# Reordered start-up stage (identity load, softplus, first convolution tiles) and a later slot for the last early expert step

A Trainium2 kernel in raw Bass, reviewed for correctness before it was run.

## The reference

~~~python
import numpy as np
import jax
import jax.numpy as jnp
def _softmax(x, axis=-1):
    return jax.nn.softmax(x, axis=axis)
def _gelu(x):
    return jax.nn.gelu(x, approximate=True)
def _silu(x):
    return jax.nn.silu(x)
def _sigmoid(x):
    return jax.nn.sigmoid(x)
def _layernorm(x, axis=-1, eps=1e-05):
    m = jnp.mean(x, axis=axis, keepdims=True)
    v = jnp.var(x, axis=axis, keepdims=True)
    return (x - m) / jnp.sqrt(v + eps)
def _scatter_add(tgt, idx, src, axis=0):
    return tgt.at[idx].add(src)
def _segment_sum(src, seg, n):
    return jax.ops.segment_sum(src, seg, n)
kernel_name = 'mk_sandwich_d1_jaxref_r8_5f4898'
def setup_inputs(seed: int=0):
    np.random.seed(seed)
    _w = jnp.asarray
    def _L0_attn_setup():
        import jax, jax.numpy as jnp
        import numpy as np
        H, P, G, N, K, CS = (64, 64, 8, 128, 4, 32)
        HID = 256
        INTER = H * P
        CONV_D = INTER + 2 * G * N
        PROJ = INTER + CONV_D + H
        EPS = 1e-05
        key = jax.random.key(seed)
        ks = jax.random.split(key, 4)
        B_, L_ = (2, 256)
        return {'hidden_states': jax.random.normal(ks[0], (B_, L_, HID), jnp.float32), 'in_proj_w': jax.random.normal(ks[1], (PROJ, HID), jnp.float32) * 0.02, 'conv_w': jax.random.normal(ks[2], (CONV_D, K), jnp.float32) * 0.2, 'conv_b': jnp.zeros((CONV_D,), jnp.float32), 'dt_bias': jnp.ones((H,), jnp.float32), 'A_log': jnp.log(jnp.arange(1, H + 1, dtype=jnp.float32)), 'D': jnp.ones((H,), jnp.float32), 'norm_w': jnp.ones((INTER,), jnp.float32), 'out_proj_w': jax.random.normal(ks[3], (HID, INTER), jnp.float32) * 0.02}
    _L0_attn_in = _L0_attn_setup()
    def _L0_ffn_setup():
        import jax, jax.numpy as jnp
        import numpy as np
        B, T, C = (2, 128, 256)
        E, TOPK = (8, 2)
        F_MOE = 176
        F_SHARED = 704
        key = jax.random.key(seed)
        ks = jax.random.split(key, 9)
        s = 0.02
        return {'x': jax.random.normal(ks[0], (B, T, C), dtype=jnp.float32), 'gate_w': jax.random.normal(ks[1], (E, C), dtype=jnp.float32) * s, 'expert_fc1': jax.random.normal(ks[2], (E, F_MOE, C), dtype=jnp.float32) * s, 'expert_fc2': jax.random.normal(ks[3], (E, F_MOE, C), dtype=jnp.float32) * s, 'expert_proj': jax.random.normal(ks[4], (E, C, F_MOE), dtype=jnp.float32) * s, 'shared_fc1': jax.random.normal(ks[5], (F_SHARED, C), dtype=jnp.float32) * s, 'shared_fc2': jax.random.normal(ks[6], (F_SHARED, C), dtype=jnp.float32) * s, 'shared_proj': jax.random.normal(ks[7], (C, F_SHARED), dtype=jnp.float32) * s, 'shared_gate_w': jax.random.normal(ks[8], (1, C), dtype=jnp.float32) * s}
    _L0_ffn_in = _L0_ffn_setup()
    _d = {'L0_attn_hidden_states': _L0_attn_in['hidden_states'], 'L0_attn_in_proj_w': _L0_attn_in['in_proj_w'], 'L0_attn_conv_w': _L0_attn_in['conv_w'], 'L0_attn_conv_b': _L0_attn_in['conv_b'], 'L0_attn_dt_bias': _L0_attn_in['dt_bias'], 'L0_attn_A_log': _L0_attn_in['A_log'], 'L0_attn_D': _L0_attn_in['D'], 'L0_attn_norm_w': _L0_attn_in['norm_w'], 'L0_attn_out_proj_w': _L0_attn_in['out_proj_w'], 'L0_ffn_gate_w': _L0_ffn_in['gate_w'], 'L0_ffn_expert_fc1': _L0_ffn_in['expert_fc1'], 'L0_ffn_expert_fc2': _L0_ffn_in['expert_fc2'], 'L0_ffn_expert_proj': _L0_ffn_in['expert_proj'], 'L0_ffn_shared_fc1': _L0_ffn_in['shared_fc1'], 'L0_ffn_shared_fc2': _L0_ffn_in['shared_fc2'], 'L0_ffn_shared_proj': _L0_ffn_in['shared_proj'], 'L0_ffn_shared_gate_w': _L0_ffn_in['shared_gate_w']}
    _x0 = _d['L0_attn_hidden_states']
    _d['L0_attn_hidden_states'] = jax.random.normal(jax.random.fold_in(jax.random.key(seed), 1), (8, 256, 256), dtype=_x0.dtype)
    del _x0
    return _d
def reference(L0_attn_hidden_states, L0_attn_in_proj_w, L0_attn_conv_w, L0_attn_conv_b, L0_attn_dt_bias, L0_attn_A_log, L0_attn_D, L0_attn_norm_w, L0_attn_out_proj_w, L0_ffn_gate_w, L0_ffn_expert_fc1, L0_ffn_expert_fc2, L0_ffn_expert_proj, L0_ffn_shared_fc1, L0_ffn_shared_fc2, L0_ffn_shared_proj, L0_ffn_shared_gate_w):
    def _L0_attn_ref(hidden_states, in_proj_w, conv_w, conv_b, dt_bias, A_log, D, norm_w, out_proj_w):
        import jax, jax.numpy as jnp
        import numpy as np
        H, P, G, N, K, CS = (64, 64, 8, 128, 4, 32)
        HID = 256
        INTER = H * P
        CONV_D = INTER + 2 * G * N
        PROJ = INTER + CONV_D + H
        EPS = 1e-05
        b, l, _ = hidden_states.shape
        r = H // G
        zxbcdt = hidden_states @ in_proj_w.T
        z = zxbcdt[..., :INTER]
        xBC = zxbcdt[..., INTER:INTER + CONV_D]
        dt = zxbcdt[..., INTER + CONV_D:]
        xp = jnp.pad(xBC, ((0, 0), (K - 1, 0), (0, 0)))
        conv = conv_b
        for i in range(K):
            conv = conv + conv_w[:, i] * xp[:, i:i + l, :]
        xBC = jax.nn.silu(conv)
        x = xBC[..., :INTER]
        Bm = xBC[..., INTER:INTER + G * N]
        Cm = xBC[..., INTER + G * N:]
        dt = jax.nn.softplus(dt + dt_bias)
        A = -jnp.exp(A_log)
        nc = l // CS
        x_c = x.reshape(b, nc, CS, G, r, P)
        dt_c = dt.reshape(b, nc, CS, G, r)
        B_c = Bm.reshape(b, nc, CS, G, N)
        C_c = Cm.reshape(b, nc, CS, G, N)
        dA = dt_c * A.reshape(G, r)
        dA_cs = jnp.cumsum(dA, axis=2)
        diff = dA_cs[:, :, :, None] - dA_cs[:, :, None]
        mask = jnp.tril(jnp.ones((CS, CS), bool))[None, None, :, :, None, None]
        Lmat = jnp.exp(jnp.where(mask, diff, -jnp.inf))
        CB = jnp.einsum('bzign,bzjgn->bzijg', C_c, B_c)
        M = CB[..., None] * Lmat * dt_c[:, :, None]
        Y_diag = jnp.einsum('bzijgr,bzjgrp->bzigrp', M, x_c)
        w = jnp.exp(dA_cs[:, :, -1:] - dA_cs) * dt_c
        states = jnp.einsum('bzjgn,bzjgr,bzjgrp->bzgrpn', B_c, w, x_c)
        chunk_decay = jnp.exp(dA_cs[:, :, -1])
        def step(S, inp):
            d, s = inp
            return (d[..., None, None] * S + s, S)
        init = jnp.zeros((b, G, r, P, N), x.dtype)
        _, prev = jax.lax.scan(step, init, (jnp.moveaxis(chunk_decay, 1, 0), jnp.moveaxis(states, 1, 0)))
        prev = jnp.moveaxis(prev, 0, 1)
        Y_off = jnp.einsum('bzign,bzgrpn->bzigrp', C_c, prev) * jnp.exp(dA_cs)[..., None]
        Y = (Y_diag + Y_off).reshape(b, l, H, P) + D[:, None] * x.reshape(b, l, H, P)
        y = Y.reshape(b, l, INTER)
        var = jnp.mean(y * y, axis=-1, keepdims=True)
        y = norm_w * (y * jax.lax.rsqrt(var + EPS)) * jax.nn.silu(z)
        return y @ out_proj_w.T
    def _L0_ffn_ref(x, gate_w, expert_fc1, expert_fc2, expert_proj, shared_fc1, shared_fc2, shared_proj, shared_gate_w):
        import jax, jax.numpy as jnp
        import numpy as np
        B, T, C = (2, 128, 256)
        E, TOPK = (8, 2)
        F_MOE = 176
        F_SHARED = 704
        b, t, c = x.shape
        xf = x.reshape(-1, c)
        n = xf.shape[0]
        router = xf @ gate_w.T
        probs = jax.nn.softmax(router.astype(jnp.float32), axis=1).astype(x.dtype)
        top_p, top_i = jax.lax.top_k(probs, TOPK)
        combine = jnp.zeros((n, E), dtype=x.dtype).at[jnp.arange(n)[:, None], top_i].set(top_p)
        h1 = jnp.einsum('nc,efc->enf', xf, expert_fc1)
        h2 = jnp.einsum('nc,efc->enf', xf, expert_fc2)
        h = jax.nn.silu(h1) * h2
        out_e = jnp.einsum('enf,ecf->enc', h, expert_proj)
        y = jnp.einsum('ne,enc->nc', combine, out_e)
        s1 = xf @ shared_fc1.T
        s2 = xf @ shared_fc2.T
        shared = jax.nn.silu(s1) * s2 @ shared_proj.T
        y = y + jax.nn.sigmoid(xf @ shared_gate_w.T) * shared
        return y.reshape(b, t, c)
    x = L0_attn_hidden_states
    x = x + _layernorm(_L0_attn_ref(_layernorm(x, axis=-1), L0_attn_in_proj_w, L0_attn_conv_w, L0_attn_conv_b, L0_attn_dt_bias, L0_attn_A_log, L0_attn_D, L0_attn_norm_w, L0_attn_out_proj_w), axis=-1)
    x = x + _layernorm(_L0_ffn_ref(_layernorm(x, axis=-1), L0_ffn_gate_w, L0_ffn_expert_fc1, L0_ffn_expert_fc2, L0_ffn_expert_proj, L0_ffn_shared_fc1, L0_ffn_shared_fc2, L0_ffn_shared_proj, L0_ffn_shared_gate_w), axis=-1)
    return x
_drawn_inputs = setup_inputs
def setup_inputs(seed=0):
    import zlib
    import numpy as np
    out = dict(_drawn_inputs(seed))
    spreads = {'L0_attn_conv_b': (0.0, 0.1),
     'L0_attn_dt_bias': (1.0, 0.6),
     'L0_attn_D': (1.0, 0.2),
     'L0_attn_norm_w': (1.0, 0.2)}
    factors = {'L0_attn_A_log': 8.0}
    for name, (base, spread) in spreads.items():
        noise = np.random.default_rng([zlib.crc32(name.encode()), seed]).standard_normal(out[name].shape)
        drawn = base * np.exp(spread * noise) if base else spread * noise
        out[name] = jnp.asarray(drawn.astype(out[name].dtype))
    for name, factor in factors.items():
        out[name] = (out[name] * factor).astype(out[name].dtype)
    return out
~~~

## The kernel before

This version passed the check below.

Parts that the change does not touch are left out, as marked.

~~~python
import concourse.bass as bass
from concourse import mybir
from contextlib import ExitStack
def mamba_moe_sandwich_kernel(nc, x_d, wx_d, wz_d, wo_d, par_d, wdt_d, dtb_d, alog_d,
                              wf_d, wg_d, sq_const_d, mask_d, tie_d, l_const_d, r_const_d, f_hot_d, out_d):
    fp32, f32r, bf16 = mybir.dt.float32, mybir.dt.float32r, mybir.dt.bfloat16
    ALU = mybir.AluOpType
    ACT = mybir.ActivationFunctionType
    AX = mybir.AxisListType
    NBATCH, SEQ, HID = 8, 256, 256
    TOK = NBATCH * SEQ
    TILES = TOK // 128
    KH = HID // 128
    GROUPS, HPG, P = 8, 8, 64
    HEADS = GROUPS * HPG
    CT = HPG * P // 128
    CONVT = CT + 2
    TAPS = 4
    PAIRS = NBATCH // 2
    UT = 2 * SEQ
    PARTS = 3
    LROWS = PARTS * HPG
    SUMS = LROWS + PARTS
    DROWS = SUMS + 64
    INTER = HEADS * P
    E, ROUTES = 8, 9
    FT = 17
    CROWS = PARTS * ROUTES
    CHUNKS = TOK // UT
    EPS = 1e-5
    NPAR = CONVT * TAPS + CONVT + CT + CT
    PA = CONVT * TAPS + CONVT
    XBANK = (0, 1, 0, 7, 0, 1)
    ZBANK = (7, 1, 7, 1)
    BLK = 3
    BORDER = (0, 2, 1)
    outer = ExitStack()
    with outer:
        def sem(name):
            return outer.enter_context(nc.semaphore(name))
# ... lines 41 to 44 left out
        cs_parts = nc.dram_tensor("cs_parts", (GROUPS, LROWS, NBATCH * BLK * 128), bf16, kind="Internal").ap()
        def make_sb(stack):
            return lambda name, shape, dt: stack.enter_context(nc.sbuf_tensor(name, shape, dt))
        sb = make_sb(outer)
        PS = outer.enter_context(nc.psum_tensor("PS", [128, 8, 512], fp32))
# ... lines 50 to 56 left out
        XWORDS, MWORDS = CT * UT, BLK * HPG * 128
# ... lines 58 to 83 left out
        BC = sb("BC", [128, 2, 2, UT], fp32)
        mask = sb("mask", [128, BLK * 128], fp32)
        L = sb("L", [DROWS, 2, 2, BLK * 128], bf16)
        R = sb("R", [DROWS, 2, 2, 2, HPG, 64], bf16)
# ... lines 88 to 91 left out
        sb = make_sb(s0)
        umask = sb("umask", [128, 128], fp32)
        sufmask = sb("sufmask", [128, 128], fp32)
        wdt_raw = sb("wdt_raw", [128, KH, HEADS], fp32)
        wdt_hi = sb("wdt_hi", [128, KH, HEADS], f32r)
        wdt_lo = sb("wdt_lo", [128, KH, HEADS], f32r)
        dtb = sb("dtb", [128, HEADS], fp32)
        alog = sb("alog", [128, HEADS], fp32)
        expA = sb("expA", [128, HEADS], fp32)
        st0 = sb("st0", [128, TILES, 6], fp32)
        mv0 = sb("mv0", [128, TILES, 2], fp32)
# ... lines 103 to 109 left out
        CSN = NBATCH // 2 * BLK * 128
        csr = [shared[:, XWORDS + CSN * i:XWORDS + CSN * i + CSN] for i in range(2)]
        l_const = sb("l_const", [DROWS, 2 * BLK * 128], fp32)
        r_const = sb("r_const", [DROWS, HPG * 64], fp32)
        csp = [sb(f"csp{i}", [128, CSN], bf16) for i in range(PARTS)]
        x_v = outT[:, :, :].rearrange("p k t -> p (k t)").rearrange("p (t c) -> p t c", c=HID)
        xd_v = x_d.rearrange("(t p) c -> p t c", p=128)
        s_x0 = [sem(f"s0_x{i}") for i in range(4)]
        s_c0 = sem("s0_const_in")
        s_par = sem("params_in")
        s_raw = sem("weights_in")
        s_stat = sem("s0_stat")
        s_sqrt = sem("s0_sqrt")
        s_rstd = sem("s0_rstd")
        s_xn = sem("s0_xn")
        s_xt = sem("s0_xt")
        s_hi0 = sem("s0_hi")
        s_lo0 = sem("s0_lo")
        s_wdt = sem("s0_wdt")
        s_dtp = sem("s0_dt_psum")
        s_v = sem("s0_softplus_dve")
        s_a = sem("s0_softplus_act")
        s_cs = sem("s0_cs_psum")
        s_p = sem("s0_parts_act")
# ... lines 134 to 138 left out
        QT = TILES // 4
# ... lines 140 to 144 left out
        wx_hi_done, wz_hi_done, wo_hi_done, wo_scaled = sem("wx_hi_done"), sem("wz_hi_done"), sem("wo_hi_done"), sem("wo_scaled")
        cbm_done, conv_done, tap_link, m_done = sem("cb_masked"), sem("conv_done"), sem("tap_link"), sem("m_done")
        y_done, xdt_done, oacc_done = sem("y_done"), sem("xdt_done"), sem("proj_added")
        pa_done, pd_done = sem("conv_params_ready"), sem("skip_params_ready")
# ... lines 149 to 157 left out
        BANKV = (5, 5, 5, 7)
# ... lines 159 to 210 left out
        LASTO = (6, 7)
        PT = PS[:, 4, :]
        PO = PS[:, 6, :]
        PY = PS[:, 5, :].rearrange("p (c t) -> p c t", c=2)
        PD = PS[:, 2:4, :]
        def load_lr(sp, g, q, b, bt):
            need(sp, d_done, BLK * (bt - 2) + BLK)
            n = 2 * q + b
            src = cs_parts[g, :, BLK * 128 * n:BLK * 128 * n + BLK * 128]
            sp.dma_start(L[0:LROWS, b, :, :], src.unsqueeze(1).to_broadcast([LROWS, 2, BLK * 128])).then_inc(l_in[b], 16)
            rows = src.rearrange("(p h) t -> p h t", h=HPG)
            for c in range(2):
# ... lines 223 to 225 left out
        def in_proj(pe, bank, whi, wlo, c0, q, s):
# ... lines 227 to 232 left out
            mm.then_inc(s, 1)
        def conv_in(pe, g, q, v, k, free):
            need(pe, *free)
            pe.wait_ge(wx_lo_done, CONVT * g + k + 1)
            in_proj(pe, XBANK[k], wx_hi, wx_lo, 128 * k, q, a_done)
        def tap3(act, g, v, k):
            n = CONVT * v + k
            act.wait_ge(a_done, n + 1)
            act.wait_ge(pa_done, g + 1)
            need(act, xs_done, n - 2)
            act.activation(acc[:, k % 3, :], PS[:, XBANK[k], :], ACT.Identity,
                           scale=par_a[:, TAPS * k + TAPS - 1:TAPS * k + TAPS],
                           bias=par_a[:, TAPS * CONVT + k:TAPS * CONVT + k + 1]).then_inc(t0_done, 1)
        def conv_silu(act, vp, v, k):
            act.wait_ge(conv_done, CONVT * v + k + 1)
            if k < 2:
                need(act, cb_done, 2 * v - 2)
                dst = BC[:, vp, k, :]
            else:
                need(act, y_done, 4 * v - 5 + (k - 2) // 2)
                dst = xT[vp][:, k - 2, :]
            act.activation(dst, acc[:, k % 3, :], ACT.Silu).then_inc(xs_done, 1)
        def split_x_hi(act, g, k):
            act.wait_ge(s_raw, 48 * g + 16)
            need(act, a_done, CONVT * PAIRS * g - CONVT + k + 1)
            act.activation(wx_hi[:, :, 128 * k:128 * k + 128], wraw_x[:, :, 128 * k:128 * k + 128],
                           ACT.Copy).then_inc(wx_hi_done, 1)
        def split_z_hi(act, g, ct):
            act.wait_ge(s_raw, 48 * g + 32)
            need(act, z_done, CT * PAIRS * g - CT + ct + 1)
            act.activation(wz_hi[:, :, 128 * ct:128 * ct + 128], wraw_z[:, :, 128 * ct:128 * ct + 128],
                           ACT.Copy).then_inc(wz_hi_done, 1)
        def conv(dve, g, v, k, s):
            n = CONVT * v + k
            if s == 1:
                dve.wait_ge(t0_done, n + 1)
                dve.wait_ge(pa_done, g + 1)
            else:
                dve.wait_ge(tap_link, 2 * n + s - 1)
            src = PS[:, XBANK[k], :].rearrange("p (b t) -> p b t", b=2)
            dst = acc[:, k % 3, :].rearrange("p (b t) -> p b t", b=2)
            dve.scalar_tensor_tensor(dst[:, :, s:SEQ], src[:, :, 0:SEQ - s],
                                     par_a[:, TAPS * k + TAPS - 1 - s:TAPS * k + TAPS - s],
                                     dst[:, :, s:SEQ], ALU.mult, ALU.add)\
               .then_inc(conv_done if s == TAPS - 1 else tap_link, 1)
        def conv_params(dve, g):
            dve.wait_ge(s_par, 16 * g + 16)
            need(dve, t0_done, CONVT * PAIRS * g)
            need(dve, conv_done, CONVT * PAIRS * g)
            dve.tensor_copy(par_a[:, :], praw[:, 0:PA]).then_inc(pa_done, 1)
        def split_x_lo(pool, g, k):
            pool.wait_ge(wx_hi_done, CONVT * g + k + 1)
            n = slice(128 * k, 128 * k + 128)
            pool.tensor_tensor(wx_lo[:, :, n], wraw_x[:, :, n], wx_hi[:, :, n].bitcast(fp32),
                               ALU.subtract).then_inc(wx_lo_done, 1)
        def split_z_lo(pool, g, ct):
            pool.wait_ge(wz_hi_done, CT * g + ct + 1)
            n = slice(128 * ct, 128 * ct + 128)
            pool.tensor_tensor(wz_lo[:, :, n], wraw_z[:, :, n], wz_hi[:, :, n].bitcast(fp32),
                               ALU.subtract).then_inc(wz_lo_done, 1)
        with nc.Block() as block:
            @block.sync
            def _(sp):
                for i in range(4):
                    sp.dma_start(x_v[:, QT * i:QT * i + QT, :], xd_v[:, QT * i:QT * i + QT, :]).then_inc(s_x0[i], 16)
                for dst, src in ((ident, sq_const_d[:, 0:128]), (umask, sq_const_d[:, 128:256]),
                                 (sufmask, sq_const_d[:, 256:384]), (mask, mask_d), (dtb, dtb_d),
                                 (alog, alog_d), (l_const, l_const_d), (r_const, r_const_d)):
                    sp.dma_start(dst[:, :], src).then_inc(s_c0, 16)
                sp.dma_start(wdt_raw[:, :, :], wdt_d.rearrange("p (k n) -> p k n", k=KH)).then_inc(s_c0, 16)
                sp.dma_start(praw[:, :], par_d[0, :, :]).then_inc(s_par, 16)
                sp.dma_start(wraw[:, :], wx_d[0, :, :]).then_inc(s_raw, 16)
                sp.wait_ge(wx_lo_done, CONVT)
                sp.dma_start(wraw[:, 0:KH * CT * 128], wz_d[0, :, :]).then_inc(s_raw, 16)
                for i in range(PARTS):
                    sp.wait_ge(s_p, i + 1)
                    for hf in range(2):
                        sp.dma_start(cs_parts[:, HPG * i:HPG * i + HPG, CSN * hf:CSN * hf + CSN],
                                     csp[i][HEADS * hf:HEADS * hf + HEADS, :]).then_inc(s_scr, 16)
                sp.wait_ge(s_scr, 16 * PARTS * 2)
                sp.wait_ge(s_ms, 9)
                load_lr(sp, 0, 0, 0, 0)
                load_lr(sp, 0, 0, 1, 1)
            @block.gpsimd
            def _(pool):
                pool.memset(epsc[:, :], EPS).then_inc(s_ms, 1)
                pool.memset(ones[:, :], 1.0).then_inc(s_ms, 1)
                pool.memset(ssq[:, :], 0.0).then_inc(s_ms, 1)
                pool.wait_ge(s_c0, 16 * 9)
                def constant_rows(b):
                    pool.tensor_copy(L[:, b, :, :], l_const[:, :].rearrange("p (s n) -> p s n", s=2)).then_inc(s_ms, 1)
                    for c in range(2):
                        pool.tensor_copy(R[:, b, c, :, :, :].rearrange("p s h i -> p s (h i)"),
                                         r_const[:, :].unsqueeze(1).to_broadcast([DROWS, 2, HPG * 64])).then_inc(s_ms, 1)
                constant_rows(0)
                for k in range(CONVT):
                    split_x_lo(pool, 0, k)
                constant_rows(1)
# ... lines 331 to 335 left out
            def _(dve):
# ... lines 337 to 372 left out
                dve.tensor_tensor(wdt_lo[:, :, :], wdt_raw[:, :, :], wdt_hi[:, :, :].bitcast(fp32),
                                  ALU.subtract).then_inc(s_wdt, 1)
                for i in range(1, 4):
                    low(i)
                conv_params(dve, 0)
                per_head = lambda v: v.rearrange("p (t h) -> p t h", h=HEADS)
                dve.wait_ge(s_dtt, 1)
                dve.tensor_tensor(per_head(dt_v), PS[:, 2:4, :].rearrange("p b (t h) -> p (b t) h", h=HEADS),
                                  dtb[:, :].unsqueeze(1).to_broadcast([128, TILES, HEADS]), ALU.add).then_inc(s_v, 1)
                dve.wait_ge(s_a, 2)
                dve.tensor_scalar(dt_w, dt_e, 1.0, None, ALU.add).then_inc(s_v, 1)
                dve.wait_ge(s_v, 2)
                dve.scalar_tensor_tensor(dt_r[:, :], dt_w, -1.0, dt_e, ALU.add, ALU.subtract).then_inc(s_v, 1)
                dve.wait_ge(s_a, 4)
                dve.wait_ge(s_v, 3)
                dve.tensor_tensor(dt_r[:, :], dt_r[:, :], dt_e, ALU.mult).then_inc(s_v, 1)
                dve.wait_ge(s_v, 4)
                dve.tensor_tensor(dt_l, dt_l, dt_r[:, :], ALU.subtract).then_inc(s_v, 1)
                dve.wait_ge(s_v, 5)
                dt_flat = dt_sb[:, :, :, :].rearrange("p t g h -> p (t g h)")
                dve.scalar_tensor_tensor(dt_flat, dt_v, 0.0, dt_l, ALU.max, ALU.add).then_inc(s_v, 1)
                dve.wait_ge(s_v, 6)
                dve.wait_ge(s_a, 5)
                dve.scalar_tensor_tensor(per_head(dt_r[:, :]), per_head(dt_flat), -1.0,
                                         expA[:, :].unsqueeze(1).to_broadcast([128, TILES, HEADS]),
                                         ALU.mult, ALU.mult).then_inc(s_v, 1)
                by_seq = lambda v: v[:, :].rearrange("p (b n) -> p b n", n=BLK * 128)
                for k in range(CONVT):
                    if 0 < k < PARTS:
                        i = k - 1
                        src = PS[:, 2:6, 0:BLK * 128] if i == 0 else by_seq(csr[0])
                        dve.wait_ge(s_p, i + 1)
                        dve.tensor_tensor(by_seq(csr[i]), src, by_seq(csp[i]), ALU.subtract).then_inc(s_r, 1)
                    for s in range(1, TAPS):
                        conv(dve, 0, 0, k, s)
            @block.scalar
            def _(act):
                act.wait_ge(s_ms, 1)
                for i in range(4):
                    act.wait_ge(s_stat, 2 * i + 2)
                    act.activation(std0[:, QT * i:QT * i + QT], mv0[:, QT * i:QT * i + QT, 1], ACT.Sqrt,
                                   bias=epsc[:, 0:1]).then_inc(s_sqrt, 1)
                act.wait_ge(s_c0, 16 * 9)
                act.activation(wdt_hi[:, :, :], wdt_raw[:, :, :], ACT.Copy).then_inc(s_wdt, 1)
                for n in range(4 * KH):
                    i, k = n // KH, n % KH
                    act.wait_ge(s_xt, n + 1)
                    act.activation(xnT_hi[:, k, 512 * i:512 * i + 512], PS[:, n, :], ACT.Copy).then_inc(s_hi0, 1)
                for i in range(4):
                    act.wait_ge(s_dtp, i + 1)
                    act.activation(dtT[:, 512 * i:512 * i + 512], PS[0:HEADS, 2 + i, :], ACT.Copy).then_inc(s_dtT, 1)
                for k in range(CONVT):
                    split_x_hi(act, 0, k)
                act.wait_ge(s_v, 1)
                act.activation(dt_e, dt_v, ACT.Abs).then_inc(s_a, 1)
                act.wait_ge(s_a, 1)
                act.activation(dt_e, dt_e, ACT.Exp, scale=-1.0).then_inc(s_a, 1)
                act.wait_ge(s_v, 2)
                act.activation(dt_l, dt_w, ACT.Ln).then_inc(s_a, 1)
                act.wait_ge(s_a, 3)
                act.wait_ge(s_v, 3)
                act.activation(dt_e, dt_l, ACT.Exp, scale=-1.0).then_inc(s_a, 1)
                act.activation(expA[:, :], alog[:, :], ACT.Exp).then_inc(s_a, 1)
                tap3(act, 0, 0, 0)
                tap3(act, 0, 0, 1)
                for ct in range(CT):
                    split_z_hi(act, 0, ct)
                def part(i):
                    if i == 0:
                        act.wait_ge(s_cs, 1)
                        act.activation(csp[0][:, :].rearrange("p (b n) -> p b n", n=BLK * 128),
                                       PS[:, 2:6, 0:BLK * 128], ACT.Copy).then_inc(s_p, 1)
                    else:
                        act.wait_ge(s_r, i)
                        act.activation(csp[i][:, :], csr[i - 1][:, :], ACT.Copy).then_inc(s_p, 1)
                part(0)
                part(1)
                tap3(act, 0, 0, 2)
                part(2)
                conv_silu(act, 0, 0, 0)
                tap3(act, 0, 0, 3)
                for k in range(1, CONVT):
                    conv_silu(act, 0, 0, k)
                    if k + 3 < CONVT:
                        tap3(act, 0, 0, k + 3)
            @block.tensor
            def _(pe):
                pe.wait_ge(s_c0, 16 * 9)
                for i in range(4):
                    pe.wait_ge(s_xn, i + 1)
                    for k in range(KH):
                        for t in range(QT):
                            mm = pe.transpose(PS[:, KH * i + k, 128 * t:128 * t + 128],
                                              xn[:, QT * i + t, 128 * k:128 * k + 128], ident[:, :])
                        mm.then_inc(s_xt, 1)
                pe.wait_ge(s_wdt, 2)
                for i in range(4):
# ... lines 470 to 474 left out
                                           start=(n == 0), stop=(n == 3 * KH - 1))
                            n += 1
                    mm.then_inc(s_dtp, 1)
                for t in range(TILES):
                    if t % QT == 0:
                        pe.wait_ge(s_dtT, max(t // QT + 1, 2))
                    mm = pe.transpose(PS[:, 2 + t // 8, HEADS * (t % 8):HEADS * (t % 8) + HEADS],
                                      dtT[:, 128 * t:128 * t + 128], ident[0:HEADS, 0:HEADS])
                mm.then_inc(s_dtt, 1)
                conv_in(pe, 0, 0, 0, 0, (conv_done, 0))
                conv_in(pe, 0, 0, 0, 1, (conv_done, 0))
                pe.wait_ge(s_v, 7)
                for b in range(NBATCH):
                    hf, bb = b // 4, b % 4
                    for blk, (c, m) in enumerate(((0, umask), (0, sufmask), (1, umask))):
                        t = 2 * b + c
                        mm = pe.matmul(PS[HEADS * hf:HEADS * hf + HEADS, 2 + bb, 128 * blk:128 * blk + 128],
                                       dt_r[:, HEADS * t:HEADS * t + HEADS], m[:, :], start=True, stop=True)
                mm.then_inc(s_cs, 1)
                for k in range(2, CONVT):
                    conv_in(pe, 0, 0, 0, k, (conv_done, (0, 0, 1, 0, 3, 2)[k]))
        s0.close()
        sb = make_sb(mamba)
        par_d_sb = sb("par_d_sb", [128, CT], fp32)
        xdt = sb("xdt", [128, 2, 2, HPG, P], fp32)
        M = [shared[:, XWORDS:].rearrange("p (k h i) -> p k h i", k=BLK, h=HPG),
             sb("M", [128, BLK, HPG, 128], fp32)]
        cbm = sb("cbm", [128, BLK * 128], fp32)
        sz = sb("sz", [128, CT, UT], fp32)
        y = sb("y", [128, 2, 2, SEQ], fp32)
# ... lines 505 to 513 left out
        with nc.Block() as block:
            @block.sync
            def _(sp):
                def body(g, last):
                    for q in range(PAIRS):
# ... lines 519 to 522 left out
                        for b in range(2):
                            if not (last and q == PAIRS - 1):
                                nq = (q + 1) % PAIRS
                                load_lr(sp, g + 1 if q == PAIRS - 1 else g, nq, b, 2 * u + b + 2)
                            if last:
                                continue
                            if q == 1 and b == 0:
                                sp.wait_ge(wo_lo_done, CT * (g + 1))
                                sp.wait_ge(pd_done, g + 1)
                                sp.dma_start(praw[:, :], par_d[g + 1, :, :]).then_inc(s_par, 16)
                                sp.dma_start(wraw[:, :], wx_d[g + 1, :, :]).then_inc(s_raw, 16)
                            if q == 3 and b == 0:
                                sp.wait_ge(wx_lo_done, CONVT * (g + 2))
                                sp.dma_start(wraw[:, 0:KH * CT * 128], wz_d[g + 1, :, :]).then_inc(s_raw, 16)
                groups(sp, body)
# ... lines 538 to 545 left out
            def _(pe):
# ... lines 547 to 550 left out
                def c_by_b(u, up, b, bt):
                    pe.wait_ge(xs_done, CONVT * u + 2)
                    if b == 0:
                        need(pe, oacc_done, KH * (u - 1))
# ... lines 555 to 571 left out
                def turn_x(u, up, b, bt, c):
                    if c == 0:
                        pe.wait_ge(xs_done, CONVT * u + CONVT)
                    need(pe, xdt_done, 2 * bt + c)
                    t = SEQ * b + 128 * c
# ... lines 577 to 670 left out
                pe.wait_ge(zs_done, CT * PAIRS * GROUPS)
                pe.wait_ge(conv_done, CONVT * PAIRS * GROUPS)
                pe.wait_ge(oacc_done, KH * (PAIRS * (GROUPS - 1) + 2))
                turn_out(pe, 1)
# ... lines 675 to 683 left out
            def _(act):
# ... lines 685 to 688 left out
                def decay_exp(par, bt, n):
                    act.wait_ge(d_done, BLK * bt + n + 1)
                    need(act, yt_done, 2 * bt - 2)
                    act.activation(M[par][:, BORDER[n], :, :].rearrange("p h (s i) -> p s h i", s=2),
                                   PD.rearrange("p s (h i) -> p s h i", i=64), ACT.Exp).then_inc(exp_done, 1)
                def square(bt, half):
                    n = 2 * bt + half
# ... lines 696 to 791 left out
            def _(dve):
# ... lines 793 to 902 left out
                add_skip(GROUPS - 1, 1, 1, end - 1, 1)
                dve.wait_ge(xs_done, CONVT * PAIRS * GROUPS)
                stats(dve, 0)
                stats(dve, 1)
# ... lines 907 to 996 left out
        AHEAD = 3
        END = CHUNKS * FT
        EARLY = CHUNKS * AHEAD
        PSTEPS = [(c, f) for c in range(CHUNKS) for f in range(AHEAD)]
        BUF = (2, 3, 0)
# ... lines 1002 to 1007 left out
        NLG = ROUTES + 1
# ... lines 1009 to 1045 left out
        LBANK = (2, 3, 0, 1)
# ... lines 1047 to 1055 left out
        SUMB = (2, 6, 4, 2)
        ADDS = CHUNKS - EARLY
        with nc.Block() as block:
            @block.sync
            def _(sp):
                for f in range(2):
                    sp.dma_start(wf_raw[:, f, :], wf_d[f, :, :]).then_inc(s_f[f], 16)
                for dst, src in ((wg_raw[:, :, :], wg_d.rearrange("p (k n) -> p k n", k=KH)),
                                 (tie[:, :], tie_d), (hot_raw, f_hot_d)):
                    sp.dma_start(dst, src).then_inc(s_in, 16)
                def reload(f, par):
                    sp.wait_ge(wfl_done, f + 1)
# ... lines 1068 to 1079 left out
            def _(pe):
# ... lines 1081 to 1107 left out
                def j_parity(j, c):
                    return j % 2 if isinstance(j, int) else c % 2
                def early(p):
                    c, f = PSTEPS[p]
                    pe.wait_ge(wfl_done, f + 1)
# ... lines 1113 to 1131 left out
                def shares(bank, par, slot, first, last):
                    for m in range(KH):
                        w0 = 512 + 128 * m
                        for n, (whl, hhl) in enumerate(((wf_hi, h_hi), (wf_hi, h_lo), (wf_lo, h_hi))):
                            mm = pe.matmul(PS[:, bank + m, :], whl[:, par, w0:w0 + 128], hhl[:, slot, :],
                                           start=(first and n == 0), stop=(last and n == 2))
                    mm.then_inc(p_done, 1)
                def project_early(p):
                    c, f = PSTEPS[p]
                    pe.wait_ge(hlo_done, p + 1)
                    if c == 3 and f == 0:
                        pe.wait_ge(fa_done, 1)
                    shares(SUMB[c], BUF[f], p % CHUNKS, f == 0, f == AHEAD - 1)
                def turn_sum(i):
                    pe.wait_ge(fa_done, END + ADDS - CHUNKS + i + 1)
                    if i < 2:
                        pe.wait_ge(hm_done, END)
                    else:
                        pe.wait_ge(hc_done, END)
                    for t in range(QT):
                        for k in range(KH):
                            mm = pe.transpose(rows_ps(BANK4[i], t)[:, 128 * k:128 * k + 128],
                                              outT[:, k, UT * i + 128 * t:UT * i + 128 * t + 128], ident[:, :])
                    mm.then_inc(s_tr4, 1)
                sum_squares(pe, CHUNKS - 1)
# ... lines 1157 to 1159 left out
                turn_normed(0)
                early(0)
                turn_normed(1)
                early(1)
                early(2)
                turn_normed(2)
                early(3)
                turn_normed(3)
                logits(0)
                logits(1)
                early(4)
                logits(2)
                logits(3)
                early(5)
                pe.wait_ge(s_lc, CHUNKS)
                for t in range(TILES):
                    mm = pe.transpose(PS[:, 0, NLG * t:NLG * t + NLG], lgT[:, 128 * t:128 * t + 128], ident[0:NLG, 0:NLG])
                mm.then_inc(s_lt, 1)
                for p in range(6, EARLY - 1):
                    early(p)
                pe.wait_ge(s_cp, PARTS)
                cps = PS[0:CROWS, 2:4, :].bitcast(bf16).rearrange("p b t -> p (b t)")
                for t in range(TILES):
                    mm = pe.transpose(cps[:, 128 * t:128 * t + 128],
                                      cparts[:, t, :, :].rearrange("p a r -> p (a r)"), ident_b[:, :])
                mm.then_inc(s_ct, 1)
                early(EARLY - 1)
                pe.wait_ge(s_cc, 1)
                pe.wait_ge(hm_done, EARLY)
                for p, (c, f) in enumerate(PSTEPS):
                    need(pe, hc_done, p - 1)
                    route_weight(f, c, p % 2)
                    if p >= 2:
                        project_early(p - 2)
                pe.wait_ge(fa_done, CHUNKS - 1)
                def body(f, filled, par, before, last):
                    pe.wait_ge(wfl_done, f + 1)
                    for c in range(CHUNKS):
                        j = CHUNKS * f + c
                        pe.wait_ge(hc_done, j - 1)
                        hidden(j, par, c)
                        route_weight(f, c, c % 2)
                        if isinstance(j, int) and j - 2 < EARLY:
                            project_early(j - 2)
                        else:
# ... lines 1205 to 1212 left out
            def _(act):
                def split(f, filled, par, buf):
                    act.wait_ge(s_f[par], 16 * (filled + 1))
                    if not (isinstance(f, int) and f <= AHEAD):
                        act.wait_ge(p_done, CHUNKS * (f - 1))
                    act.activation(wf_hi[:, buf, :], wf_raw[:, par, :], ACT.Copy).then_inc(wfh_done, 1)
# ... lines 1219 to 1227 left out
                def high_x(i):
                    for k in range(KH):
                        act.wait_ge(s_t2, KH * i + k + 1)
                        act.activation(xnT_hi[:, k, UT * i:UT * i + UT], PS[:, BANK2[i] + k, :], ACT.Copy).then_inc(s_h2, 1)
                def silu(j, par):
                    act.wait_ge(f1_done, j + 1)
                    need(act, hm_done, j - 1)
# ... lines 1235 to 1251 left out
                row_std(act, 3)
                silu(0, 0)
                high_x(1)
                split(2, 1, 0, BUF[2])
                act.wait_ge(s_in, 16 * 3)
                act.activation(wg_hi[:, :, :], wg_raw[:, :, :], ACT.Copy).then_inc(s_gh, 1)
                silu(1, 1)
                row_std2(2)
                row_std2(3)
                normed(2)
                normed(3)
                silu(2, 0)
                high_x(2)
                silu(3, 1)
                high_x(3)
                split(AHEAD, 1, 1, 1)
                for i in range(CHUNKS):
                    copy_logits(i)
                for p in range(4, 7):
                    silu(p, p % 2)
                act.wait_ge(s_q, 1)
                act.activation(pr[:, :, :], pr[:, :, :], ACT.Exp).then_inc(s_e, 1)
                act.activation(sm[:, :], lg[:, :, E], ACT.Exp, scale=-1.0).then_inc(s_e, 1)
                for p in range(7, EARLY):
                    silu(p, p % 2)
                for p in range(EARLY):
                    high(p, p % CHUNKS)
                def body(f, filled, par, before, last):
                    for c in range(CHUNKS):
                        j = CHUNKS * f + c
                        silu(j, c % 2)
                        high(j, c)
                        if c == 2 and not (isinstance(f, int) and f == FT - 1):
                            split(f + 1, filled + par, 1 - par, 1 - par)
                pair_loop(act, body)
                for i in range(CHUNKS):
                    act.wait_ge(s_ag4, 2 * i + 2)
# ... lines 1289 to 1295 left out
            def _(dve):
# ... lines 1297 to 1315 left out
                def gated(j, par, slot):
                    dve.wait_ge(sl_done, j + 1)
                    dve.wait_ge(f2_done, j + 1)
                    dve.tensor_tensor(hm[:, slot, :], PS[:, 6 + par, :], sl[:, par, :], ALU.mult).then_inc(hm_done, 1)
                def early(p):
                    gated(p, p % 2, p)
                def routed(j, par, slot):
                    dve.wait_ge(g_done, j + 1)
                    need(dve, hlo_done, j - 1)
# ... lines 1325 to 1360 left out
                dve.tensor_copy(f_hot[:, :], hot_raw)
                early(4)
                dve.wait_ge(s_lt, 1)
                linked(dve, dve.tensor_copy(lg[:, :, :], PS[:, 0, 0:TILES * NLG].rearrange("p (t r) -> p t r", t=TILES)))
                linked(dve, dve.tensor_reduce(mx[:, :], lg[:, :, 0:E], AX.X, ALU.max))
                dve.tensor_tensor(pr[:, :, :], lg[:, :, 0:E], mx[:, :].unsqueeze(2).to_broadcast([128, TILES, E]),
                                  ALU.subtract).then_inc(s_q, 1)
                early(5)
                early(6)
                dve.wait_ge(s_e, 1)
                dve.tensor_reduce(mx[:, :], pr[:, :, :], AX.X, ALU.add)
# ... lines 1372 to 1382 left out
                linked(dve, dve.tensor_tensor(eqs[:, :, :, :], other, own, ALU.is_equal))
                early(7)
                linked(dve, dve.tensor_tensor(eqs[:, :, :, :], eqs[:, :, :, :], first, ALU.mult))
                early(8)
                linked(dve, dve.tensor_tensor(gts[:, :, :, :], gts[:, :, :, :], eqs[:, :, :, :], ALU.add))
                linked(dve, dve.tensor_reduce(rank[:, :, :], gts[:, :, :, :], AX.X, ALU.add))
                early(9)
                linked(dve, dve.scalar_tensor_tensor(comb[:, :, 0:E], rank[:, :, :], 2.0, pr[:, :, :], ALU.is_lt, ALU.mult))
                src = comb
                for i in range(PARTS):
                    dve.tensor_copy(cparts[:, :, i, :], src[:, :, :]).then_inc(s_cp, 1)
                    if i < PARTS - 1:
                        dve.wait_ge(s_cp, i + 1)
                        linked(dve, dve.tensor_tensor(comb_r[:, :, :], src[:, :, :], cparts[:, :, i, :], ALU.subtract))
                        src = comb_r
                early(10)
                dve.wait_ge(s_ct, 1)
                dve.tensor_copy(combT[:, :], PS[0:CROWS, 2:4, :].bitcast(bf16).rearrange("p b t -> p (b t)")).then_inc(s_cc, 1)
                early(11)
                for p, (c, f) in enumerate(PSTEPS):
                    if p == 0:
                        dve.wait_ge(hm_done, EARLY)
                    routed(p, p % 2, p)
                    if p >= 2 and PSTEPS[p - 2][1] == AHEAD - 1:
                        first_sum(PSTEPS[p - 2][0])
                def body(f, filled, par, before, last):
                    for c in range(CHUNKS):
                        j = CHUNKS * f + c
                        gated(j, c % 2, c % 2)
                        dve.wait_ge(hm_done, j + 1)
                        routed(j, c % 2, c % 2)
                        if not (isinstance(j, int) and j - 2 < EARLY):
                            add_up(j - 2, (c - 2) % CHUNKS)
                        elif PSTEPS[j - 2][1] == AHEAD - 1:
# ... lines 1417 to 1473 left out
def kernel(L0_attn_hidden_states, L0_attn_in_proj_w, L0_attn_conv_w, L0_attn_conv_b, L0_attn_dt_bias,
# ... lines 1475 to 1481 left out
    G, CT, HID, INTER, GN, H = 8, 4, 256, 4096, 1024, 64
    E, F, FS, FT = 8, 176, 704, 17
# ... lines 1484 to 1488 left out
    def by_group(bcx, *rest):
        B, C, X = bcx
# ... lines 1491 to 1512 left out
    tie = np.tile(one(np.arange(E)[None, :] < np.arange(E)[:, None]).reshape(1, -1), (128, 1))
# ... lines 1514 to 1516 left out
    r_const = np.concatenate([np.repeat(np.tile(-np.eye(8, dtype=np.float32), (3, 1)), 64, axis=1),
                              np.zeros((3, 512), np.float32),
                              np.tile(np.eye(64, dtype=np.float32) * np.float32(-2.0 ** 120), (1, 8))])
    route = np.concatenate([np.repeat(np.arange(E), F), np.full(FT * 128 - E * F, E)])
    f_hot = np.tile(one(np.arange(E + 1)[:, None] == route[None, :]), (3, 1))
    ins = dict(x=x, wx=k_major(by_group(bcx(np.concatenate([wx, wB, wC])), HID)), wz=k_major(wz.reshape(G, -1, HID)),
               wo=wo, par=par, wdt=k_major(wdt[None])[0], dtb=np.tile(a(L0_attn_dt_bias), (128, 1)),
               alog=np.tile(a(L0_attn_A_log), (128, 1)), wf=wf, wg=k_major(wg[None])[0], squares=squares, mask=mask,
# ... lines 1525 to 1527 left out
    for name, v in ins.items():
        v = np.ascontiguousarray(v)
        arrays[f"in_{name}"] = v
        aps.append(nc.dram_tensor(f"in_{name}", v.shape, mb.dt.from_np(v.dtype), kind="ExternalInput").ap())
    aps.append(nc.dram_tensor("out", x.shape, mb.dt.float32, kind="ExternalOutput").ap())
# ... lines 1533 to 1536 left out
~~~

## The change

The change shortens two stretches where engines wait on one another. In the first stage the identity matrix gets its own semaphore and is loaded right after the first quarter of x, so the transposes need not wait for every constant. `expA` is computed earlier, and convolution work for group 0 fills gaps in the softplus chain and the cumulative-sum split. In the expert stage the last early hidden step moves behind the first two routing matmuls, and the wait that protects its PSUM banks moves to the first projection that reuses them.

~~~diff
--- before.py
+++ after.py
@@ -115,8 +115,9 @@
         x_v = outT[:, :, :].rearrange("p k t -> p (k t)").rearrange("p (t c) -> p t c", c=HID)
         xd_v = x_d.rearrange("(t p) c -> p t c", p=128)
         s_x0 = [sem(f"s0_x{i}") for i in range(4)]
         s_c0 = sem("s0_const_in")
+        s_id = sem("s0_ident_in")
         s_par = sem("params_in")
         s_raw = sem("weights_in")
         s_stat = sem("s0_stat")
         s_sqrt = sem("s0_sqrt")
@@ -294,9 +295,11 @@
             @block.sync
             def _(sp):
                 for i in range(4):
                     sp.dma_start(x_v[:, QT * i:QT * i + QT, :], xd_v[:, QT * i:QT * i + QT, :]).then_inc(s_x0[i], 16)
-                for dst, src in ((ident, sq_const_d[:, 0:128]), (umask, sq_const_d[:, 128:256]),
+                    if i == 0:
+                        sp.dma_start(ident[:, :], sq_const_d[:, 0:128]).then_inc(s_id, 16)
+                for dst, src in ((umask, sq_const_d[:, 128:256]),
                                  (sufmask, sq_const_d[:, 256:384]), (mask, mask_d), (dtb, dtb_d),
                                  (alog, alog_d), (l_const, l_const_d), (r_const, r_const_d)):
                     sp.dma_start(dst[:, :], src).then_inc(s_c0, 16)
                 sp.dma_start(wdt_raw[:, :, :], wdt_d.rearrange("p (k n) -> p k n", k=KH)).then_inc(s_c0, 16)
@@ -317,9 +320,9 @@
             def _(pool):
                 pool.memset(epsc[:, :], EPS).then_inc(s_ms, 1)
                 pool.memset(ones[:, :], 1.0).then_inc(s_ms, 1)
                 pool.memset(ssq[:, :], 0.0).then_inc(s_ms, 1)
-                pool.wait_ge(s_c0, 16 * 9)
+                pool.wait_ge(s_c0, 16 * 8)
                 def constant_rows(b):
                     pool.tensor_copy(L[:, b, :, :], l_const[:, :].rearrange("p (s n) -> p s n", s=2)).then_inc(s_ms, 1)
                     for c in range(2):
                         pool.tensor_copy(R[:, b, c, :, :, :].rearrange("p s h i -> p s (h i)"),
@@ -378,29 +381,30 @@
                 per_head = lambda v: v.rearrange("p (t h) -> p t h", h=HEADS)
                 dve.wait_ge(s_dtt, 1)
                 dve.tensor_tensor(per_head(dt_v), PS[:, 2:4, :].rearrange("p b (t h) -> p (b t) h", h=HEADS),
                                   dtb[:, :].unsqueeze(1).to_broadcast([128, TILES, HEADS]), ALU.add).then_inc(s_v, 1)
-                dve.wait_ge(s_a, 2)
+                dve.wait_ge(s_a, 3)
                 dve.tensor_scalar(dt_w, dt_e, 1.0, None, ALU.add).then_inc(s_v, 1)
                 dve.wait_ge(s_v, 2)
                 dve.scalar_tensor_tensor(dt_r[:, :], dt_w, -1.0, dt_e, ALU.add, ALU.subtract).then_inc(s_v, 1)
-                dve.wait_ge(s_a, 4)
+                for s in range(1, TAPS):
+                    conv(dve, 0, 0, 0, s)
+                dve.wait_ge(s_a, 5)
                 dve.wait_ge(s_v, 3)
                 dve.tensor_tensor(dt_r[:, :], dt_r[:, :], dt_e, ALU.mult).then_inc(s_v, 1)
                 dve.wait_ge(s_v, 4)
                 dve.tensor_tensor(dt_l, dt_l, dt_r[:, :], ALU.subtract).then_inc(s_v, 1)
                 dve.wait_ge(s_v, 5)
                 dt_flat = dt_sb[:, :, :, :].rearrange("p t g h -> p (t g h)")
                 dve.scalar_tensor_tensor(dt_flat, dt_v, 0.0, dt_l, ALU.max, ALU.add).then_inc(s_v, 1)
                 dve.wait_ge(s_v, 6)
-                dve.wait_ge(s_a, 5)
                 dve.scalar_tensor_tensor(per_head(dt_r[:, :]), per_head(dt_flat), -1.0,
                                          expA[:, :].unsqueeze(1).to_broadcast([128, TILES, HEADS]),
                                          ALU.mult, ALU.mult).then_inc(s_v, 1)
                 by_seq = lambda v: v[:, :].rearrange("p (b n) -> p b n", n=BLK * 128)
-                for k in range(CONVT):
-                    if 0 < k < PARTS:
-                        i = k - 1
+                for k in range(1, CONVT):
+                    if k > CONVT - PARTS:
+                        i = k - (CONVT - PARTS + 1)
                         src = PS[:, 2:6, 0:BLK * 128] if i == 0 else by_seq(csr[0])
                         dve.wait_ge(s_p, i + 1)
                         dve.tensor_tensor(by_seq(csr[i]), src, by_seq(csp[i]), ALU.subtract).then_inc(s_r, 1)
                     for s in range(1, TAPS):
@@ -411,54 +415,58 @@
                 for i in range(4):
                     act.wait_ge(s_stat, 2 * i + 2)
                     act.activation(std0[:, QT * i:QT * i + QT], mv0[:, QT * i:QT * i + QT, 1], ACT.Sqrt,
                                    bias=epsc[:, 0:1]).then_inc(s_sqrt, 1)
-                act.wait_ge(s_c0, 16 * 9)
+                act.wait_ge(s_c0, 16 * 8)
                 act.activation(wdt_hi[:, :, :], wdt_raw[:, :, :], ACT.Copy).then_inc(s_wdt, 1)
                 for n in range(4 * KH):
                     i, k = n // KH, n % KH
                     act.wait_ge(s_xt, n + 1)
                     act.activation(xnT_hi[:, k, 512 * i:512 * i + 512], PS[:, n, :], ACT.Copy).then_inc(s_hi0, 1)
+                act.activation(expA[:, :], alog[:, :], ACT.Exp).then_inc(s_a, 1)
                 for i in range(4):
                     act.wait_ge(s_dtp, i + 1)
                     act.activation(dtT[:, 512 * i:512 * i + 512], PS[0:HEADS, 2 + i, :], ACT.Copy).then_inc(s_dtT, 1)
                 for k in range(CONVT):
                     split_x_hi(act, 0, k)
                 act.wait_ge(s_v, 1)
                 act.activation(dt_e, dt_v, ACT.Abs).then_inc(s_a, 1)
-                act.wait_ge(s_a, 1)
+                act.wait_ge(s_a, 2)
                 act.activation(dt_e, dt_e, ACT.Exp, scale=-1.0).then_inc(s_a, 1)
+                tap3(act, 0, 0, 0)
                 act.wait_ge(s_v, 2)
                 act.activation(dt_l, dt_w, ACT.Ln).then_inc(s_a, 1)
-                act.wait_ge(s_a, 3)
+                act.wait_ge(s_a, 4)
                 act.wait_ge(s_v, 3)
                 act.activation(dt_e, dt_l, ACT.Exp, scale=-1.0).then_inc(s_a, 1)
-                act.activation(expA[:, :], alog[:, :], ACT.Exp).then_inc(s_a, 1)
-                tap3(act, 0, 0, 0)
                 tap3(act, 0, 0, 1)
                 for ct in range(CT):
                     split_z_hi(act, 0, ct)
+                tap3(act, 0, 0, 2)
                 def part(i):
                     if i == 0:
                         act.wait_ge(s_cs, 1)
                         act.activation(csp[0][:, :].rearrange("p (b n) -> p b n", n=BLK * 128),
                                        PS[:, 2:6, 0:BLK * 128], ACT.Copy).then_inc(s_p, 1)
                     else:
                         act.wait_ge(s_r, i)
                         act.activation(csp[i][:, :], csr[i - 1][:, :], ACT.Copy).then_inc(s_p, 1)
+                conv_silu(act, 0, 0, 0)
+                conv_silu(act, 0, 0, 1)
+                tap3(act, 0, 0, 3)
+                conv_silu(act, 0, 0, 2)
                 part(0)
+                tap3(act, 0, 0, 4)
                 part(1)
-                tap3(act, 0, 0, 2)
+                tap3(act, 0, 0, 5)
+                conv_silu(act, 0, 0, 3)
                 part(2)
-                conv_silu(act, 0, 0, 0)
-                tap3(act, 0, 0, 3)
-                for k in range(1, CONVT):
-                    conv_silu(act, 0, 0, k)
-                    if k + 3 < CONVT:
-                        tap3(act, 0, 0, k + 3)
+                conv_silu(act, 0, 0, 4)
+                conv_silu(act, 0, 0, 5)
             @block.tensor
             def _(pe):
-                pe.wait_ge(s_c0, 16 * 9)
+                XFREE = (0, 0, 1, 0, 3, 2)
+                pe.wait_ge(s_id, 16)
                 for i in range(4):
                     pe.wait_ge(s_xn, i + 1)
                     for k in range(KH):
                         for t in range(QT):
@@ -480,20 +488,20 @@
                         pe.wait_ge(s_dtT, max(t // QT + 1, 2))
                     mm = pe.transpose(PS[:, 2 + t // 8, HEADS * (t % 8):HEADS * (t % 8) + HEADS],
                                       dtT[:, 128 * t:128 * t + 128], ident[0:HEADS, 0:HEADS])
                 mm.then_inc(s_dtt, 1)
-                conv_in(pe, 0, 0, 0, 0, (conv_done, 0))
-                conv_in(pe, 0, 0, 0, 1, (conv_done, 0))
+                for k in range(4):
+                    conv_in(pe, 0, 0, 0, k, (conv_done, XFREE[k]))
                 pe.wait_ge(s_v, 7)
                 for b in range(NBATCH):
                     hf, bb = b // 4, b % 4
                     for blk, (c, m) in enumerate(((0, umask), (0, sufmask), (1, umask))):
                         t = 2 * b + c
                         mm = pe.matmul(PS[HEADS * hf:HEADS * hf + HEADS, 2 + bb, 128 * blk:128 * blk + 128],
                                        dt_r[:, HEADS * t:HEADS * t + HEADS], m[:, :], start=True, stop=True)
                 mm.then_inc(s_cs, 1)
-                for k in range(2, CONVT):
-                    conv_in(pe, 0, 0, 0, k, (conv_done, (0, 0, 1, 0, 3, 2)[k]))
+                for k in range(4, CONVT):
+                    conv_in(pe, 0, 0, 0, k, (conv_done, XFREE[k]))
         s0.close()
         sb = make_sb(mamba)
         par_d_sb = sb("par_d_sb", [128, CT], fp32)
         xdt = sb("xdt", [128, 2, 2, HPG, P], fp32)
@@ -1138,8 +1146,10 @@
                     mm.then_inc(p_done, 1)
                 def project_early(p):
                     c, f = PSTEPS[p]
                     pe.wait_ge(hlo_done, p + 1)
+                    if c == 1 and f == 0:
+                        pe.wait_ge(hm_done, EARLY)
                     if c == 3 and f == 0:
                         pe.wait_ge(fa_done, 1)
                     shares(SUMB[c], BUF[f], p % CHUNKS, f == 0, f == AHEAD - 1)
                 def turn_sum(i):
@@ -1182,14 +1192,14 @@
                 for t in range(TILES):
                     mm = pe.transpose(cps[:, 128 * t:128 * t + 128],
                                       cparts[:, t, :, :].rearrange("p a r -> p (a r)"), ident_b[:, :])
                 mm.then_inc(s_ct, 1)
-                early(EARLY - 1)
                 pe.wait_ge(s_cc, 1)
-                pe.wait_ge(hm_done, EARLY)
                 for p, (c, f) in enumerate(PSTEPS):
                     need(pe, hc_done, p - 1)
                     route_weight(f, c, p % 2)
+                    if p == 1:
+                        early(EARLY - 1)
                     if p >= 2:
                         project_early(p - 2)
                 pe.wait_ge(fa_done, CHUNKS - 1)
                 def body(f, filled, par, before, last):
@@ -1271,12 +1281,14 @@
                     silu(p, p % 2)
                 act.wait_ge(s_q, 1)
                 act.activation(pr[:, :, :], pr[:, :, :], ACT.Exp).then_inc(s_e, 1)
                 act.activation(sm[:, :], lg[:, :, E], ACT.Exp, scale=-1.0).then_inc(s_e, 1)
-                for p in range(7, EARLY):
+                for p in range(7, EARLY - 1):
                     silu(p, p % 2)
                 for p in range(EARLY):
                     high(p, p % CHUNKS)
+                    if p == 1:
+                        silu(EARLY - 1, (EARLY - 1) % 2)
                 def body(f, filled, par, before, last):
                     for c in range(CHUNKS):
                         j = CHUNKS * f + c
                         silu(j, c % 2)
@@ -1397,13 +1409,15 @@
                         src = comb_r
                 early(10)
                 dve.wait_ge(s_ct, 1)
                 dve.tensor_copy(combT[:, :], PS[0:CROWS, 2:4, :].bitcast(bf16).rearrange("p b t -> p (b t)")).then_inc(s_cc, 1)
-                early(11)
                 for p, (c, f) in enumerate(PSTEPS):
                     if p == 0:
+                        dve.wait_ge(hm_done, EARLY - 1)
+                    routed(p, p % 2, p)
+                    if p == 1:
+                        early(EARLY - 1)
                         dve.wait_ge(hm_done, EARLY)
-                    routed(p, p % 2, p)
                     if p >= 2 and PSTEPS[p - 2][1] == AHEAD - 1:
                         first_sum(PSTEPS[p - 2][0])
                 def body(f, filled, par, before, last):
                     for c in range(CHUNKS):
~~~

## The check

The check is the build for the chip, then a run in the instruction-level simulator with its race detector on. The run must end, and the outputs must be finite and agree with the reference within bounds. The ways it can end:

A. it passes
B. a data race: two accesses to the same memory (SBUF, PSUM or DRAM) that nothing orders, a PSUM bank conflict among them
C. a semaphore race: a wait that different increments can meet, or an increment or clear that is not ordered with a wait and can change what the wait sees
D. deadlock or hang: instructions wait on each other for ever, whether the build finds the cycle, the simulator stops, or the run times out
E. NaN or inf turns up in an output or on the way
F. wrong values: finite, but they differ from the reference by more than the check allows
G. a read of memory that was never written or still holds another tile's data, or an access out of bounds
H. the build refuses the kernel: no space, an operand or instruction that the hardware rules do not allow, or a check of the builder such as low-precision accumulation
I. the chip stops the program with an error

## The review, before the run

**Constant loads.** Seven DMAs in the list plus `wdt_raw` put 8×16 on `s_c0`, and the Pool and ACT waits both say `16 * 8`. `ident` alone raises `s_id`, and PE waits 16 for it. PE no longer waits on `s_c0`, but it reads `umask` and `sufmask` after `pe.wait_ge(s_wdt, 2)`. ACT's share of that count follows ACT's `s_c0` wait. DVE reads `dtb` after `s_dtt`, which comes later still. A leftover `16 * 9` wait in the omitted DVE lines would hang, but DVE's visible operands need no such wait.

**`s_a` renumbering.** The order is now expA 1, Abs 2, Exp 3, Ln 4, Exp 5.
- `dt_w` waits 3, the in-place Exp waits 2, the second Exp waits 4 and the DVE product waits 5. All match.
- `expA` is read after the wait for 5, so the dropped later wait is covered.
- ACT overwrites `dt_e` only after `s_v` 3, the last DVE read of the old value.

**First-stage progress.**
- `tap3(0)` needs `a_done` 1 and `pa_done` 1. Both come from work placed before the softplus waits.
- DVE `conv 0` needs `t0_done` 1, and ACT issues that tap before waiting for `s_v` 2. PE's third `conv_in` needs `conv_done` 1. It stands ahead of `s_v` 7, but `conv 0` depends on nothing PE issues later.
- ACT then runs silu 0, silu 1, tap 3, silu 2, part 0, tap 4, part 1, tap 5. DVE runs conv 1, 2, 3, residual 0, conv 4, residual 1, conv 5.
- Part 1 needs `s_r` 1, which needs only part 0 and conv 3. Tap 4 needs `conv_in` 4, hence `conv_done` 3, which needs tap 2. No cycle.

**PSUM in the first stage.** Tiles use banks 0,1,0,7,0,1 with `XFREE` 0,0,1,0,3,2. Bank 0 is refilled after conv 0 and again after conv 2; bank 1 after conv 1. Bank 7's old transpose must be consumed before the dt projection uses its split halves. The cumulative sums stay in banks 2–5 behind `s_v` 7.

**`acc` slots.** Taps 3, 4 and 5 need `xs_done` 1, 2 and 3. Silu 0, 1 and 2 precede them.

**Least trusted place.** `dt_v`, `dt_e`, `dt_w` and `dt_l` are views whose backing is not shown. Silu 0 now writes `BC[:, 0, 0, :]` after only `conv_done` 1, possibly before `s_v` 4–6 have read those views. Tap 0 also writes `acc` slot 0, possibly before `dt_w` is written. A view inside `BC` would race. One in the first two `acc` slots would race or corrupt values. Each view has 1024 words per partition, so four make 4096, the size of a normalised-x or `outT` buffer, which is the likelier home. Silu 1 and later silus follow DVE work behind `s_v` 6, so an overlay on `xT` is safe. `csr` starts at `XWORDS` and is still written only after `s_p` 1.

**Expert stage.**
- PE issues route 0, route 1, early 11, route 2. ACT issues high 0, high 1, silu 11. DVE issues routed 0, routed 1, gated 11.
- Routes 0 and 1 need no `hc_done`. High 1 needs routed 1, which needs route 1. Silu 11 needs early 11, and gated 11 needs both. The chain closes without a cycle.
- `routed(0)` and `routed(1)` read `hm` slots 0 and 1, covered by `hm_done` 11. The wait for 12 follows gated 11 and covers slot 11.
- Gated 11 reads bank 7, and the f1 partner appears to be bank 5. Chunk 0 projects into 2–3, cleared by `s_cc`. Chunk 1 is the first into 6–7, and its new `hm_done` wait stands before `shares`. Chunk 2, in 4–5, comes later. `hm_done` 12 also implies `sl_done` 12.
- `sl` parity 1 is reused after gated 9, through `need(act, hm_done, j - 1)`.

**Numerics.** The arithmetic and its operands are unchanged; only the order moves.

Chances: A 83, B 7, C 1, D 4, E 1, F 2, G 1, H 1, I 0.

Forecast: A.

## The result

The version passed the check.

## Which parts matter

Each of these was run through the same check:

- the change without its part at lines 382 to 395 (from `dve.wait_ge(s_a, 2)`) of the kernel before: failed with a data race ("RaceCondition: Single-core race (core 0) / WRITE(xn) without proper synchronization with prior op READ(xn) which is DVE instruction #64, but this WRITE is only synchronized with DVE instructions through #63. / Prior Instruction I-217 : DVE TensorScalarPtr wait:S[s0_softplus_act]>=2 out=[dt.float32@xn_set+2048:[[4096, 128], [1, 1024]]] in=[dt.float32@xn_set+1024:[[4096, 128], [1, 1024]], 1] op0=AluOpType.add reverse0=False op1=AluOpType.bypass reverse1=False apply_transpose=False is_tensor_scalar_addr=False is_scalar_tensor_tensor=False is_tensor_tensor_s")
- the change without its part at lines 400 to 436 (from `for k in range(CONVT):`) of the kernel before: deadlocked ("DeadlockException: Deadlock detected! / simulate(): machine quiescent with 57 timeline(s) still parked — deadlock: /   core 0 I-100: parked on SemWait { wait: SyncWait { sync_type: semaphore, id: 139, ant_name: Some("wx_hi_done"), wait_mode: sem_ge_imm, wait_value: Some(1), wait_reg: None }, receive_overhead_ns: 35 }")

## Why

The reordered kernel passes because each moved instruction took its count and its guard along. Two runs with a part left out bear this out for the `s_a` and `s_c0` counts of the first stage.

**`s_a` renumbering.** ACT now raises `s_a` in the order expA 1, Abs 2, Exp 3, Ln 4, Exp 5. DVE therefore waits `dve.wait_ge(s_a, 3)` before `dt_w` and `dve.wait_ge(s_a, 5)` before the product.

With that part of the DVE code put back, the old waits return and conv 0 is issued nowhere, since the kept loop starts at k = 1; the run failed on a race. The printed reader waits `S[s0_softplus_act]>=2`, reads `xn_set+1024` and writes `xn_set+2048`, with `op0=AluOpType.add`. That fits `dve.tensor_scalar(dt_w, dt_e, 1.0, None, ALU.add)`. With the new ACT order, count 2 is only Abs, so the read of `dt_e` is unordered against ACT's in-place Exp. The writer's name is not printed. "Only synchronized with DVE instructions through #63" fits that Exp, whose DVE wait is `s_v` 1. In the passing version the read waits for count 3, and ACT rewrites `dt_e` only after `act.wait_ge(s_v, 3)`.

The same message places `dt_e` and `dt_w` in `xn`, so silus 0 and 1, which write `BC`, a tensor of its own, do not touch them. The homes of `acc`, `dt_v` and `dt_l` are still not printed. The pass shows no conflict on them.

**Constant count.** `ident` left the `s_c0` group, so `s_c0` ends at 8×16 = 128. With lines 400 to 436 put back as before, ACT again asks for `16 * 9` = 144, which never comes.

That wait stands before `split_x_hi(act, 0, k)` in ACT's code, so `wx_hi_done` is never raised. Pool's first `split_x_lo` waits for `wx_hi_done` 1, which fits the printed parked wait. The same part also restores the old `s_a` order. There the kept DVE wait for 3 would need Ln, and Ln waits `s_v` 2, which `dt_w` raises. That cycle lies further on; the run did not need to reach it.

In the passing version PE waits `s_id` 16 for `ident`. It reads `umask` and `sufmask` after `s_wdt` 2, and ACT's share of that count follows its `s_c0` wait.

**Convolution and residual order.** ACT issues silu 0, silu 1, tap 3, silu 2, part 0, tap 4, part 1. DVE issues residual 0 at k = 4 and residual 1 at k = 5.

The old guard `0 < k < PARTS` on its own would deadlock (by reading, not run). DVE would wait `s_p` 1 ahead of conv 1. ACT, ahead of part 0, would wait for `conv_done` 2 in silu 1.

Bank reuse holds through `XFREE`. Tile 2 waits conv 0 for bank 0, tile 4 waits conv 2, and tile 5 waits conv 1 for bank 1. `acc` slots follow `xs_done` 1, 2 and 3 at taps 3, 4 and 5.

**Expert stage.** PE issues `early(EARLY - 1)` after the second `route_weight`. ACT issues silu 11 after high 1. DVE issues gated 11 after `routed(1)`. No visible wait among these points backwards.

The old `pe.wait_ge(hm_done, EARLY)` ahead of the loop would have hung (not run). It would stand before `early(11)`, whose result gated 11 needs to raise that count. Now it stands before the first chunk-1 projection, which writes banks 6 and 7; gated 11 reads bank 7.

**Not settled.** No run removed the new `hm_done` wait alone. The order through `hlo_done` might already cover it, but its producer is not printed. The `s_id` split and the expert stage were not tested by a run with a part left out.

## On a chip

The pass does not show that the new order is faster. The page "ScalarE: Activation LUTs" of the Trainium skill puts a switch to another activation table set at about 2.66 µs, and no timing is shown for the rearranged Exp, Ln, Copy and Silu calls.

## The review in hindsight

The forecast was right. The deciding step was renumbering by hand: "`dt_w` waits 3, the in-place Exp waits 2, the second Exp waits 4 and the DVE product waits 5. All match." The first run shows that a DVE side still at the old numbers races at exactly `dt_w`. The remark that a leftover `16 * 9` wait would hang names the mechanism that suffices for the second run's deadlock.

The place it trusted least was the home of the `dt` views. It inferred an `xn`-sized buffer from four views of 1024 words, and the race text confirms this for `dt_e` and `dt_w`. Its suspicion of `BC` and `acc` was reasonable, since the backing lines are left out, and it rightly kept the odds low. No real flaw shows in its counts. The cycle checks for the residual order and for the late hidden step hold as written.

## What to carry to other kernels

When an instruction that raises a counting semaphore moves earlier, recheck the number in every wait on that semaphore on all engines. An unchanged wait can still be met, but by the wrong producer, and then the fault can be a race instead of a hang. When one DMA leaves a counted group, find every wait on the group's total, and check that the readers of the moved data are ordered after its new semaphore. A wait left at the old sum does not end if nothing else raises the semaphore, and the wait named first in the report may be on another engine.
